# A change to a kernel

A Trainium2 kernel in raw Bass. Each change is traced through the code before it is run; then its result is given, and at the end why.

## The inputs

From the reference program:

~~~python
kernel_name = 'mk_vit_tower_d1_tok_img1024_r4_e47d9e'
~~~

The reference program's inputs, by name, type and shape:

~~~text
x: float32 [64, 3, 96, 96]
L0_tok_cls_token: float32 [1, 1, 256]
L0_tok_cls_pos_embedding: float32 [1, 1, 256]
L0_tok_ln1_g: float32 [768]
L0_tok_ln1_b: float32 [768]
L0_tok_W: float32 [768, 256]
L0_tok_bias: float32 [256]
L0_tok_ln2_g: float32 [256]
L0_tok_ln2_b: float32 [256]
L0_attn_Wqkv: float32 [256, 768]
L0_attn_bqkv: float32 [768]
L0_attn_Wout: float32 [256, 256]
L0_attn_bout: float32 [256]
L0_ffn_W1: float32 [1024, 256]
L0_ffn_b1: float32 [1024]
L0_ffn_W2: float32 [256, 1024]
L0_ffn_b2: float32 [256]
~~~

## The kernel

This version passes the check below. Parts that the changes do not touch are left out, as marked.

~~~python
from contextlib import ExitStack
import numpy as np
import concourse.bass as bass
from concourse import mybir
ALU = mybir.AluOpType
ACT = mybir.ActivationFunctionType
AX = mybir.AxisListType
F32 = mybir.dt.float32
BF16 = mybir.dt.bfloat16
B, CH, IMG, PS = 64, 3, 96, 16
HP = IMG // PS
TOK = HP * HP + 1
D = 256
NH, HD = 16, 16
F = 1024
PD = CH * PS * PS
KP = PD // 128
NT = B * TOK // 128
RL = B * TOK - 128 * NT
COLS = B * TOK
NP = B // 2
PW = 2 * TOK
K3 = 3 * TOK
SPAN = 64 + TOK
V3 = 3 * TOK
VW = HD + 1
HC = NH // 2
VROW = 2 * HC * VW
LAG = 9
HB = LAG - 2
# ... lines 31 to 48 left out
    hot = row[:, None] % TOK == np.arange(TOK)[None, :]
# ... lines 50 to 58 left out
FTAB = 128 + NH + 2 + 2 + 2 + TOK + D
NTAB = FTAB + 2 * (NT + 1) * HD
# ... lines 61 to 70 left out
def vit_block(nc, a, out):
    with ExitStack() as ctx:
# ... lines 73 to 76 left out
        tab = sb("tab", [128, NTAB])
        ident = tab[:, 0:128]
        vmask_o, pmask_o = 128, 128 + NH
        taken_o = pmask_o + 2
        patch_o, cls_o, hot_o, pe_o = taken_o + 2, taken_o + 3, taken_o + 4, taken_o + 4 + TOK
        cos_o, sin_o = FTAB, FTAB + (NT + 1) * HD
        w_in = sb("w_in", [128, KP, D])
        byp = sb("byp", [128, 2 * KP + 2])
        b1n, g1, b_v = byp[:, 0:KP], byp[:, KP:2 * KP], byp[:, 2 * KP:2 * KP + 2]
        wide = sb("wide", [128, 2 * D + F])
        g2, fb1, fb2 = wide[:, 0:D], wide[:, D:D + F], wide[:, D + F:2 * D + F]
        w_qk = sb("w_qk", [128, 2, 2 * D])
        w_v = sb("w_v", [128, 2, D])
        w_o = sb("w_o", [128, 2, D])
        w1t = sb("w1t", [128, 2, F], BF16)
        w2t = sb("w2t", [128, 8, D], BF16)
        pos_rows = sb("pos_rows", [K3, 5 * D], BF16)
        PE_ROWS, C_ROWS, QK_ROWS, O_ROWS = (0, D), (D, 2 * D), (2 * D, 4 * D), (4 * D, 5 * D)
        hot = sb("hot", [K3, COLS], BF16)
        onesf = sb("onesf", [128, 128])
        ones_c = sb("ones_c", [128, 1])
        nhalf = sb("nhalf", [128, 1])
# ... lines 99 to 107 left out
        qkT = sb("qkT", [128, 6, COLS])
        vsc = nc.dram_tensor("vsc", (COLS + 16, VROW), F32, kind="Internal").ap()
        def carve(region, layout):
            at, made = 0, []
# ... lines 112 to 125 left out
        w_raw, offs, brow, bhi, bres, bmid = carve(early, [
            ([KP, D], F32), ([7 * D], F32), ([2 * D], F32), ([5 * D], BF16), ([5 * D], F32), ([5 * D], BF16)])
        cls0, cls1, b2n, bfix, qko = (offs[0:K3, a * D:b * D] for a, b in ((0, 1), (1, 2), (2, 3), (3, 4), (4, 7)))
# ... lines 129 to 133 left out
        later = carve(pix[:, GPX:NT * PD], 2 * [
            ([NH, 64], F32), ([HC, 2, TOK], F32), ([NH], F32), ([NH], F32), ([2, 128], BF16), ([D], F32)]
            + 4 * [([D], F32)] + 4 * [([2, 2, HC * VW], F32)])
        pr, pT, mx, rec, nT, ob = zip(later[:6], later[6:12])
# ... lines 138 to 151 stand in the diff
        ).split()
        S = {n: sem(n) for n in names}
        ld_x = [sem(f"ld_x{t}") for t in range(NT + 1)]
        def cols(canvas, t, n):
            return canvas[:, :, bass.ds(128 * t, n)]
        def spread_row(v, n, parts=128):
            return bass.AP(v.tensor, v.offset, [[0, parts], [1, n]])
        def two(name, shape, dt=F32):
# ... lines 160 to 167 left out
        hnT = [sb(f"hnT{u}", [128, 2, 128]) for u in range(HB)]
        vt = two("vt", [128, 2, HC, VW])
# ... lines 170 to 172 left out
        def rows(t):
            return RL if isinstance(t, int) and t == NT else 128
        def war(eng, s, t, behind=2):
            if not isinstance(t, int) or t >= behind:
                eng.wait_ge(S[s], t - behind + 1)
        def apart(eng, s, n):
            eng.wait_ge(s, n)
            eng.sem_inc(S["apart"], 1)
        ps_xT = bass.AP(ps, 0, [[4096, 128], [128, KP], [1, 128]])
        def ps_y(u):
            return ps[:, 2 + u, 0:D]
# ... lines 184 to 198 stand in the diff
            return (PW * p + PW - 1) // 128 + 1
        ps_z = ps[:, 0, 0:D]
        ps_nT = ps[:, 1, 0:D].rearrange("p (k c) -> p k c", k=2)
        ps_f = bass.AP(ps, 1024, [[4096, 128], [1, F]])
        ps_n2T = bass.AP(ps, 2048, [[4096, 128], [128, 8], [1, 128]])
# ... lines 204 to 206 left out
        @block.sync
        def _(sp):
            def load_x(t):
                n = rows(t)
# ... lines 211 to 225 stand in the diff
                sp.wait_ge(S["v_evac"], t + 1)
                sp.dma_start(vsc[128 * t:128 * t + n, :], vt[t % 2][0:n, :, :, :].rearrange("p e g c -> p (e g c)")
                             ).then_inc(S[f"v_stored{t % 2}"], 16)
            def load_values(p):
                if p < 4:
                    sp.wait_ge(S["v_zero"], p + 1)
                else:
                    sp.wait_ge(S["o_ready"], p - 3)
                for e in range(2):
                    src = bass.AP(vsc.tensor, PW * p * VROW + e * HC * VW,
                                  [[VROW, 48], [TOK * VROW, 2], [1, HC * VW]])
                    sp.dma_start(vb[p % 4][64 * e:64 * e + 48, :, e, :], src).then_inc(S[f"vb{p % 4}"], 16)
            sp.wait_ge(S["x_norm"], 6)
            sp.dma_start(w1[:], a["W1"].rearrange("(k p) n -> p k n", p=128)).then_inc(S["ld_f1"], 16)
            sp.dma_start(w2[:], a["W2"].rearrange("(k p) n -> p k n", p=128)).then_inc(S["ld_f2"], 16)
            for t in range(NT):
                store_values(t)
            sp.wait_ge(S["v_stored0"], 16 * (NT // 2))
            sp.wait_ge(S["v_stored1"], 16 * (NT // 2))
# ... lines 245 to 247 left out
            sp.wait_ge(S["v_stored0"], 16 * (NT // 2 + 1))
# ... lines 249 to 251 left out
            for t in range(NT + 1):
                sp.wait_ge(S["e_out"], t + 1)
                n = rows(t)
                sp.dma_start(flat_out[128 * t:128 * t + n, :], ob[t % 2][0:n, :]).then_inc(S[f"stored{t % 2}"], 16)
            sp.wait_ge(S["stored0"], 16 * (NT // 2 + 1))
# ... lines 257 to 269 stand in the diff
                    mm = pe.matmul(ps[0:K3, 7, 0:D], bass.AP(byp, 2 * KP + k, [[2 * KP + 2, 128], [0, K3]]),
                                   w_o[:, k, :], start=(k == 0), stop=(k == 1))
                mm.then_inc(S["orow"], 1)
            def add_rows(dst, t, which, only=False):
                a0, a1 = which
                return pe.matmul(dst, hot[:, bass.ds(128 * t, rows(t))], pos_rows[:, a0:a1], start=only, stop=True)
            def turn_pixels(t):
                pe.wait_ge(S["x_norm"], t + 1)
                war(pe, "x_evac", t, 1)
                n = rows(t)
                for k in range(KP):
                    mm = pe.transpose(ps_xT[:, k, 0:n], xn[t % 2][0:n, 128 * k:128 * k + 128], ident[0:n, 0:n])
                mm.then_inc(S["x_turned"], 1)
            def patch_product(t):
# ... lines 284 to 297 stand in the diff
            def value_product(t):
                pe.wait_ge(S["h_canvas"], min(t + HB - 1, NT + 1))
                war(pe, "v_evac", t, 1)
                if t == 0:
                    pe.wait_ge(S["ld_v"], 16)
                n = rows(t)
                for k in range(2):
                    mm = pe.matmul(ps_v[0:n, :], hnT[t % HB][:, k, 0:n], w_v[:, k, :], start=(k == 0), stop=(k == 1))
                mm.then_inc(S["v_ready"], 1)
            def turn_h(t):
                pe.wait_ge(S["h_norm"], t + 1)
                war(pe, "h_canvas", t, 1)
                war(pe, "v_evac", t, HB)
                n = rows(t)
                for k in range(2):
                    mm = pe.transpose(ps_hT[:, k, 0:n], hn[t % 2][0:n, 128 * k:128 * k + 128], ident[0:n, 0:n])
# ... lines 314 to 327 stand in the diff
                n = rows(t)
                for k in range(4):
                    mm = pe.transpose(ps_qkT[:, k, 0:n], qa[t % 2][0:n, 128 * k:128 * k + 128], ident[0:n, 0:n])
                mm.then_inc(S["qk_turned"], 1)
            def weight_total():
# ... lines 333 to 338 stand in the diff
                if live(s - LAG - 2, NT + 1):
                    turn_qk(s - LAG - 2)
                if live(s - 1, NT + 1):
                    if s == 15:
                        weight_total()
                    patch_product(s - 1)
                if live(s, NT + 1):
                    turn_pixels(s)
                if live(s - LAG, NT + 1):
                    qk_product(s - LAG)
# ... lines 349 to 357 stand in the diff
                war(pe, "s_sub", p, 1)
                for c in range(2):
                    for r in range(4):
                        for i in range(2):
                            at0 = PW * p + TOK * i
                            rhs = bass.AP(qkT, qkT[32 * r:32 * r + 32, 2 + c, at0:at0 + TOK].offset,
                                          [[6 * COLS, 32], [2 * COLS, 2], [1, TOK]])
                            dst = ps[64 * i:64 * i + TOK, r, 2 * TOK * c:2 * TOK * c + 2 * TOK]
                            mm = pe.matmul(dst.rearrange("p (e t) -> p e t", e=2),
                                           qkT[32 * r:32 * r + 32, c, at0:at0 + TOK], rhs, start=True, stop=True)
                mm.then_inc(S["s_ready"], 1)
            def turn_probs(p, b):
                pe.wait_ge(S["s_exp"], p + 1)
                war(pe, f"p_evac{b}", p, 1)
                for g in range(4):
                    at0 = 2 * 64 * (4 * (b - 4) + g)
                    flat = pr[p % 2][0:SPAN, :, :].rearrange("p h t -> p (h t)")
# ... lines 375 to 421 stand in the diff
            pe.wait_ge(S["w_done"], 2)
            def out_product(t):
                pe.wait_ge(S["o_canvas"], min(NP, (128 * t + 127) // PW + 1))
                war(pe, "r_sum", t, 1)
# ... lines 426 to 428 left out
                add_rows(ps_z[0:n, :], t, O_ROWS).then_inc(S["z_ready"], 1)
            def turn_n(t):
# ... lines 431 to 433 left out
                for k in range(2):
                    mm = pe.transpose(ps_nT[:, k, 0:n], hn[t % 2][0:n, 128 * k:128 * k + 128], ident[0:n, 0:n])
                mm.then_inc(S["n_turned"], 1)
            def up(t):
# ... lines 438 to 440 left out
                for j in range(2):
                    for k in range(2):
                        mm = pe.matmul(ps_f[0:n, 512 * j:512 * j + 512], nT[t % 2][:, k, 0:n],
                                       w1t[:, k, 512 * j:512 * j + 512], start=(k == 0), stop=(k == 1))
                mm.then_inc(S["f_ready"], 1)
            def turn_hidden(t):
# ... lines 447 to 449 left out
                for k in range(8):
                    mm = pe.transpose(ps_n2T[:, k, 0:n], hd[t % 3][0:n, 128 * k:128 * k + 128], ident[0:n, 0:n])
                mm.then_inc(S["f_turned"], 1)
            def down(t):
# ... lines 454 to 456 left out
                for k in range(8):
                    mm = pe.matmul(ps_e(t % 2)[0:n, :], n2T[t % 2][:, k, 0:n], w2t[:, k, :], start=(k == 0),
                                   stop=(k == 7))
                mm.then_inc(S["e_ready"], 1)
# ... lines 461 to 471 left out
            attention_step(NP + 1)
            ffn_step(0)
            attention_step(NP + 2)
            for s in range(1, NT + 8):
# ... lines 476 to 486 stand in the diff
                v.wait_ge(ld_x[t], 16)
                n = rows(t)
                for j in range(2):
                    v.bn_stats(st[t % 2][0:n, j, :], ximg[0:n, t, PD // 2 * j:PD // 2 * (j + 1)]
                               ).then_inc(S["x_stat"], 1)
            def pixel_mean(t):
                v.wait_ge(S["x_stat"], 2 * t + 2)
                war(v, "x_nmr", t)
                n = rows(t)
                v.bn_aggr(mv[t % 2][0:n, 0, :], st[t % 2][0:n, 0:2, :]).then_inc(S["x_aggr"], 1)
            def pixel_var(t):
                v.wait_ge(S["x_aggr"], t + 1)
                war(v, "x_norm", t)
                n = rows(t)
                v.tensor_scalar(rs[t % 2][0:n, 0:1], mv[t % 2][0:n, 0, 1:2], EPS, None, ALU.add
                                ).then_inc(S["x_var"], 1)
            def y_stats(t):
                v.wait_ge(S["y_ready"], t + 1)
                n = rows(t)
                v.bn_stats(st[t % 2][0:n, 2, :], ps_y(t % 2)[0:n, :]).then_inc(S["y_stat"], 1)
# ... lines 507 to 519 left out
            def h_first(t):
# ... lines 521 to 524 left out
                v.scalar_tensor_tensor(out=h[0:n, t, :], in0=ymid[t % 2][0:n, :], scalar=rs[t % 2][0:n, 1:2],
                                       in1=ps_pos[0:n, :], op0=ALU.mult, op1=ALU.add).then_inc(S["h_ready"], 1)
# ... lines 527 to 540 left out
            def tcol(o):
                return tab[0:K3, o:o + 1]
            def leave_out(out, part, less, src):
                return v.scalar_tensor_tensor(out=out, in0=part, scalar=tcol(taken_o + less), in1=src,
                                              op0=ALU.mult, op1=ALU.add)
            qo, py = slice(2 * D, 5 * D), slice(0, 2 * D)
# ... lines 547 to 590 stand in the diff
                v.wait_ge(S["w_sc"], 1)
                v.reciprocal(wrc[:, :], wsc[:, :]).then_inc(S["w_rc"], 1)
            def patch_step(s):
                if live(s - 3, NT + 1):
                    h_mean(s - 3)
                if live(s - LAG - 1, NT + 1):
                    rotate_cos(s - LAG - 1)
                if live(s - 3, NT + 1):
                    h_var(s - 3)
                if live(s - LAG - 1, NT + 1):
                    rotate_sin(s - LAG - 1)
                if live(s - 2, NT + 1):
                    y_stats(s - 2)
                if s == 16:
                    weight_scales()
                if live(s + 1, NT + 1):
                    pixel_stats(s + 1)
                if live(s - 2, NT + 1):
                    y_mean(s - 2)
                if live(s + 1, NT + 1):
                    pixel_mean(s + 1)
                if live(s - 2, NT + 1):
                    y_var(s - 2)
                if live(s + 1, NT + 1):
                    pixel_var(s + 1)
                if live(s - 2, NT + 1):
# ... lines 617 to 627 stand in the diff
                v.tensor_reduce(mx[u][0:SPAN, :].rearrange("p (r h) -> p r h", r=4), ps_s, AX.X, ALU.max
                                ).then_inc(S["s_max"], 1)
                v.wait_ge(S["s_max"], p + 1)
                war(v, "p_turned5", p)
                v.tensor_tensor(pr[u][0:SPAN, :, 0:TOK].rearrange("p (r h) t -> p r h t", r=4), ps_s,
                                mx[u][0:SPAN, :].rearrange("p (r h) -> p r h", r=4).unsqueeze(3)
                                .to_broadcast([SPAN, 4, 4, TOK]), ALU.subtract).then_inc(S["s_sub"], 1)
            def normalise(p):
                u = p % 2
# ... lines 637 to 644 stand in the diff
            def attention_step(s):
                if live(s - 3, NP):
                    normalise(s - 3)
                if live(s, NP):
# ... lines 649 to 652 left out
            v.wait_ge(S["qk_rot"], NT + 1)
            v.memset(ps[:, 6, 0:NH * VW], 1.0).then_inc(S["a_init"], 1)
            attention_step(1)
            v.wait_ge(S["qk_canvas"], NT + 1)
            v.memset(ps[:, 7, 0:NH * VW], 1.0).then_inc(S["a_init"], 1)
            for s in range(2, NP + 3):
                attention_step(s)
            def residual(t):
                v.wait_ge(S["z_ready"], t + 1)
                n = rows(t)
                v.tensor_tensor(h[0:n, t, :], ps_z[0:n, :], h[0:n, t, :], ALU.add).then_inc(S["r_sum"], 1)
# ... lines 664 to 682 left out
            def step_size(x, c, t):
                v.wait_ge(S[f"{x}_amax"], t + 1)
                n = rows(t)
                v.tensor_scalar(sc[t % 8][0:n, c + 1:c + 2], sc[t % 8][0:n, c:c + 1], EPS, 1.0 / QB, ALU.max,
                                ALU.mult).then_inc(S[f"{x}_xs"], 1)
            def steps_per_unit(x, c, t):
                v.wait_ge(S[f"{x}_xs"], t + 1)
# ... lines 690 to 695 stand in the diff
                n = rows(t)
                v.scalar_tensor_tensor(out=hd[t % 3][0:n, :], in0=ps_f[0:n, :], scalar=sc[t % 8][0:n, 3:4],
                                       in1=fb1[0:n, :], op0=ALU.mult, op1=ALU.add).then_inc(S["f_sum"], 1)
            def finish(t):
# ... lines 700 to 706 left out
                v.scalar_tensor_tensor(out=ob[u][0:n, :], in0=ps_e(u)[0:n, :], scalar=sc[t % 8][0:n, 7:8],
                                       in1=h[0:n, t, :], op0=ALU.mult, op1=ALU.add).then_inc(S["e_out"], 1)
# ... lines 709 to 731 left out
                if live(s - 2, NT + 1):
                    step_size("r", 0, s - 2)
            for s in range(NT + 10):
                ffn_step(s)
# ... lines 736 to 746 stand in the diff
                act.wait_ge(S["x_nmr"], t + 1)
                war(act, "x_turned", t)
                n = rows(t)
                act.activation(xn[t % 2][0:n, :], ximg[0:n, t, :], ACT.Identity, bias=nmr[t % 2][0:n, 0:1],
                               scale=rs[t % 2][0:n, 0:1]).then_inc(S["x_norm"], 1)
            def pixels_out(t):
                act.wait_ge(S["x_turned"], t + 1)
                war(act, "y_ready", t)
                n = rows(t)
                act.activation(xT[t % 2][:, :, 0:n], ps_xT[:, :, 0:n], ACT.Copy).then_inc(S["x_evac"], 1)
            def h_normal(t):
# ... lines 758 to 760 left out
                act.activation(hn[t % 2][0:n, :], h[0:n, t, :], ACT.Identity, bias=nmr[t % 2][0:n, 1:2],
                               scale=rs[t % 2][0:n, 2:3]).then_inc(S["h_norm"], 1)
            def h_out(t):
# ... lines 764 to 766 left out
                act.activation(hnT[t % HB][:, :, 0:n], ps_hT[:, :, 0:n], ACT.Copy).then_inc(S["h_canvas"], 1)
# ... lines 768 to 778 left out
            def qk_out(t):
                act.wait_ge(S["qk_turned"], t + 1)
                if t == 0:
                    act.wait_ge(S["b_done"], 2)
                n = rows(t)
                at0 = 128 * t
                act.activation(qkT[:, 0:2, at0:at0 + n], ps_qkT[:, 0:2, 0:n], ACT.Copy)
                for e in range(2):
                    ins = act.activation(qkT[:, 2 + 2 * e:4 + 2 * e, at0:at0 + n], ps_qkT[:, 2:4, 0:n], ACT.Copy,
                                         scale=tab[:, pmask_o + e:pmask_o + e + 1])
                ins.then_inc(S["qk_canvas"], 1)
            def patch_step(s):
                if live(s, NT + 1):
                    pixels_normal(s)
                if live(s - 4, NT + 1):
                    h_out(s - 4)
                if live(s - LAG - 1, NT + 1):
                    values_out(s - LAG - 1)
                if live(s - 3, NT + 1):
                    h_normal(s - 3)
                if live(s - LAG - 2, NT + 1):
                    qk_out(s - LAG - 2)
# ... lines 801 to 835 stand in the diff
                g0 = 4 * (b - 4)
                act.activation(pT[p % 2][0:SPAN, g0:g0 + 4, :, :], ps_pT(b), ACT.Copy).then_inc(S[f"p_evac{b}"], 1)
            def exponentials(p):
                act.wait_ge(S["s_sub"], p + 1)
                x = pr[p % 2][0:SPAN, :, 0:TOK]
# ... lines 841 to 848 stand in the diff
                if live(s, NP):
                    exponentials(s)
            attention_step(0)
            patch_step(NT + LAG + 2)
# ... lines 853 to 856 left out
            def tokens_rounded(t):
                act.wait_ge(S["r_rc"], t + 1)
                n = rows(t)
                act.activation(hn[t % 2][0:n, :], hn[t % 2][0:n, :], ACT.Identity, bias=magic[0:n, :],
                               scale=sc[t % 8][0:n, 2:3]).then_inc(S["r_rnd"], 1)
# ... lines 862 to 871 left out
            def hidden_rounded(t):
                act.wait_ge(S["f_rc"], t + 1)
                n = rows(t)
                act.activation(hd[t % 3][0:n, :], hd[t % 3][0:n, :], ACT.Identity, bias=magic[0:n, :],
                               scale=sc[t % 8][0:n, 6:7]).then_inc(S["f_rnd"], 1)
# ... lines 877 to 890 left out
                    tokens_rounded(s)
                if live(s - 3, NT + 1):
                    hidden_out(s - 3)
            for s in range(NT + 4):
# ... lines 895 to 901 stand in the diff
                pool.tensor_tensor(rs[u][0:n, i:i + 1], rs[u][0:n, i:i + 1], nhalf[0:n, :], ALU.pow
                                   ).then_inc(S[done], 1)
            def add_rotated(t):
                u = t % 2
                pool.wait_ge(S["qk_rot"], t + 1)
                n = rows(t)
                pool.tensor_tensor(qa[u][0:n, :], qa[u][0:n, :], qb[u][0:n, :], ALU.add).then_inc(S["qk_sum"], 1)
            def shift(i, c, t, ready, done):
                pool.wait_ge(S[ready], t + 1)
                n = rows(t)
                pool.tensor_scalar(nmr[t % 2][0:n, i:i + 1], mv[t % 2][0:n, c, 0:1], rs[t % 2][0:n, c:c + 1], -1.0,
                                   ALU.mult, ALU.mult).then_inc(S[done], 1)
            def patch_step(s):
                if live(s - 3, NT + 1):
                    inverse_root(2, s - 3, (s - 3) % 2, "h_var", "h_rstd")
                    shift(1, 2, s - 3, "h_rstd", "h_nmr")
                if live(s - LAG - 1, NT + 1):
                    add_rotated(s - LAG - 1)
                if live(s - 2, NT + 1):
                    inverse_root(1, s - 2, s % 2, "y_var", "y_rstd")
# ... lines 922 to 944 stand in the diff
            def ternary(i, wf, wt):
                pool.wait_ge(S["w_rc"], 1)
                pool.tensor_scalar(wf[:, :, :], wf[:, :, :], wrc[:, i:i + 1], MAGIC, ALU.mult, ALU.add
                                   ).then_inc(S["w_q"], 1)
                pool.wait_ge(S["w_q"], 2 * i + 1)
                pool.tensor_scalar(wf[:, :, :], wf[:, :, :], -MAGIC, 1.0, ALU.add, ALU.mult).then_inc(S["w_q"], 1)
# ... lines 951 to 954 left out
            pool.wait_ge(S["ld_wide"], 16)
            def add_down_offset(t):
                pool.wait_ge(S["r_norm"], t + 1)
                n = rows(t)
                pool.tensor_tensor(h[0:n, t, :], h[0:n, t, :], fb2[0:n, :], ALU.add).then_inc(S["r_bias"], 1)
            def token_shift(t):
# ... lines 961 to 963 left out
                pool.tensor_scalar(nms[t % 2][0:n, :], mv[t % 2][0:n, 3, 0:1], rs[t % 2][0:n, 3:4], -1.0,
                                   ALU.mult, ALU.mult).then_inc(S["r_nmr"], 1)
# ... lines 966 to 1030 left out
~~~

## The check

Each version is built for the chip and then run in the instruction-level simulator with its race detector on. The run must end, and the outputs must be finite and agree with the reference within bounds. A version can fail by a data race, a semaphore race, a deadlock, NaN or inf, wrong values, a read of memory that it has not written, or a refusal by the build. The simulator fills memory that was never written with NaN and refuses most reads of bytes that still belong to an earlier tile.

## Change 1, to the kernel above

~~~diff
--- before.py
+++ after.py
@@ -138,14 +138,14 @@
         at, vb = later[12:16], later[16:20]
         ps = ctx.enter_context(nc.psum_tensor("ps", [128, 8, 512], F32))
         names = (
-            "apart ld_tab ld_rot ld_w ld_byp ld_offs ld_wide ld_qk ld_v ld_o ld_f1 ld_f2 "
+            "apart ld_tab ld_pe ld_rot ld_w0 ld_w1 ld_byp ld_offs ld_rows ld_g2 ld_wide ld_qk ld_v ld_o ld_f1 ld_f2 "
             "cset crow bmix b_hi b_res b_mid b_done wg_done hot_done "
             "x_stat x_aggr x_var x_rstd x_nmr x_norm x_turned x_evac y_ready pos_ready y_stat y_aggr y_var y_rstd y_mid h_ready "
             "h_stat h_aggr h_var h_rstd h_nmr h_norm h_turned h_canvas qk_ready qk_rot qk_sum qk_turned qk_canvas "
             "w_abs w_tot w_sc w_rc w_q w_done "
             "orow v_ready v_evac v_ones v_stored0 v_stored1 v_zero p_zero vb0 vb1 vb2 vb3 "
             "a_init s_ready s_max s_sub s_exp p_turned4 p_turned5 p_evac4 p_evac5 "
-            "o_ready o_rec o_norm o_turned4 o_turned5 o_canvas4 o_canvas "
+            "o_ready o_rec o_norm o_turned o_canvas "
             "m_set z_ready r_sum r_stat r_aggr r_var r_rstd r_nmr r_norm r_amax r_xs r_rc r_dsc r_rnd r_bias n_turned "
             "n_evac f_ready f_sum f_gelu f_amax f_xs f_rc f_dsc f_rnd f_turned f_evac e_ready e_out "
             "stored0 stored1"
@@ -184,15 +184,18 @@
         ps_pos = ps[:, 4, 0:D]
         ps_hT = ps[:, 5, 0:D].rearrange("p (k c) -> p k c", k=2)
         ps_v = ps[:, 5, D:2 * D]
-        ps_qk = ps[:, 6, :]
+        def qk_bank(t):
+            return 3 if t > NT - LAG + 1 and t % 2 else 6
+        def ps_qk(t):
+            return ps[:, qk_bank(t), :]
         ps_qkT = ps[:, 7, :].rearrange("p (k c) -> p k c", k=4)
         ps_s = bass.AP(ps, 0, [[4096, SPAN], [512, 4], [TOK, 4], [1, TOK]])
         ps_w = ps[:, 2, D:D + 2]
-        O_AT = 4 * SPAN
+        O_AT = NH * VW
         def ps_pT(b):
             return bass.AP(ps, 512 * b, [[4096, SPAN], [SPAN, 4], [64, 2], [1, TOK]])
-        def ps_aT(b):
-            return bass.AP(ps, 512 * b + O_AT, [[4096, 128], [64, 2], [1, TOK]])
+        def ps_aT(u):
+            return bass.AP(ps, 512 * (6 + u) + O_AT, [[4096, 128], [SPAN, 2], [64, 2], [1, TOK]])
         def ps_o(u):
             return ps[0:SPAN, 6 + u, 0:NH * VW].rearrange("p (h c) -> p h c", c=VW)
         def tiles_of(p):
@@ -211,15 +214,27 @@
                 sp.dma_start(ximg[0:n, t, :], a["x"][128 * t:128 * t + n, :]).then_inc(ld_x[t], 16)
             w_rows = a["W"].rearrange("(k p) n -> p k n", p=128)
             load_x(0)
-            sp.dma_start(w_raw[:, 0:3, :], w_rows[:, 0:3, :]).then_inc(S["ld_w"], 16)
-            sp.dma_start(offs[0:48, :], spread_row(a["offsets"], 7 * D, 48)).then_inc(S["ld_offs"], 16)
+            sp.dma_start(w_raw[:, 0:3, :], w_rows[:, 0:3, :]).then_inc(S["ld_w0"], 16)
+            sp.dma_start(w_raw[:, 3:6, :], w_rows[:, 3:6, :]).then_inc(S["ld_w1"], 16)
             load_x(1)
+            load_x(2)
+            sp.wait_ge(S["ld_offs"], 16)
+            load_x(3)
+            sp.dma_start(offs[:, 4 * D:7 * D], spread_row(a["offsets"][4 * D:7 * D], 3 * D, 128)).then_inc(S["ld_rows"], 16)
+            sp.dma_start(w_o[:], a["Wo"].rearrange("(k p) n -> p k n", p=128)).then_inc(S["ld_o"], 16)
+            sp.wait_ge(S["x_norm"], 1)
+            load_x(4)
             sp.dma_start(w_qk[:], a["Wqk"].rearrange("(k p) n -> p k n", p=128)).then_inc(S["ld_qk"], 16)
-            load_x(2)
-            sp.dma_start(w_o[:], a["Wo"].rearrange("(k p) n -> p k n", p=128)).then_inc(S["ld_o"], 16)
-            load_x(3)
+            sp.wait_ge(S["x_norm"], 2)
+            load_x(5)
             sp.dma_start(w_v[:], a["Wv"].rearrange("(k p) n -> p k n", p=128)).then_inc(S["ld_v"], 16)
-            for t in range(4, NT + 1):
+            sp.wait_ge(S["x_norm"], 3)
+            load_x(6)
+            sp.dma_start(tab[:, FTAB:NTAB], a["table"][:, FTAB:NTAB]).then_inc(S["ld_rot"], 16)
+            sp.wait_ge(S["x_norm"], 4)
+            load_x(7)
+            sp.dma_start(wide[:, D:2 * D + F], spread_row(a["rows"][D:2 * D + F], D + F)).then_inc(S["ld_wide"], 16)
+            for t in range(8, NT + 1):
                 load_x(t)
             def store_values(t):
                 n = 128 if t < NT else RL + 16
@@ -257,13 +272,15 @@
             sp.wait_ge(S["stored1"], 16 * (NT // 2))
         @block.tensor
         def _(pe):
-            pe.wait_ge(S["ld_w"], 32)
-            pe.wait_ge(S["ld_byp"], 16)
-            for k in range(KP):
-                mm = pe.matmul(ps[0:K3, 6, 0:D], bass.AP(byp, k, [[2 * KP + 2, 128], [0, K3]]), w_raw[:, k, :],
-                               start=(k == 0), stop=(k == KP - 1))
-            mm.then_inc(S["crow"], 1)
-            pe.wait_ge(S["ld_tab"], 16)
+            def patch_offset():
+                pe.wait_ge(S["ld_w0"], 16)
+                pe.wait_ge(S["ld_byp"], 16)
+                for k in range(KP):
+                    if k == 3:
+                        pe.wait_ge(S["ld_w1"], 16)
+                    mm = pe.matmul(ps[0:K3, 6, 0:D], bass.AP(byp, k, [[2 * KP + 2, 128], [0, K3]]), w_raw[:, k, :],
+                                   start=(k == 0), stop=(k == KP - 1))
+                mm.then_inc(S["crow"], 1)
             def out_offset():
                 pe.wait_ge(S["ld_o"], 16)
                 for k in range(2):
@@ -284,14 +301,16 @@
                 pe.wait_ge(S["x_evac"], t + 1)
                 war(pe, "y_mid", t)
                 if t == 0:
-                    pe.wait_ge(S["wg_done"], 1)
+                    pe.wait_ge(S["wg_done"], 2)
                 n, dst = rows(t), ps_y(t % 2)
                 for k in range(KP):
                     pe.matmul(dst[0:n, :], xT[t % 2][:, k, 0:n], w_in[:, k, :], start=(k == 0), stop=False)
-                if t == 0:
-                    pe.wait_ge(S["hot_done"], 1)
-                    pe.wait_ge(S["b_done"], 1)
-                add_rows(dst[0:n, :], t, C_ROWS).then_inc(S["y_ready"], 1)
+                if t >= 2:
+                    product_offset(t)
+            def product_offset(t):
+                if t >= 2:
+                    pe.wait_ge(S["hot_done"], min(t, 16))
+                add_rows(ps_y(t % 2)[0:rows(t), :], t, C_ROWS).then_inc(S["y_ready"], 1)
             def position_rows(t):
                 war(pe, "h_ready", t, 1)
                 add_rows(ps_pos[0:rows(t), :], t, PE_ROWS, only=True).then_inc(S["pos_ready"], 1)
@@ -314,14 +333,16 @@
                 mm.then_inc(S["h_turned"], 1)
             def qk_product(t):
                 pe.wait_ge(S["h_canvas"], t + 1)
-                war(pe, "qk_rot", t, 1)
+                war(pe, "qk_rot", t, 2 if t > NT - LAG + 1 else 1)
                 if t == 0:
                     pe.wait_ge(S["ld_qk"], 16)
                     pe.wait_ge(S["b_done"], 2)
-                n = rows(t)
+                if qk_bank(t) == 3:
+                    pe.wait_ge(S["y_mid"], NT)
+                n, dst = rows(t), ps_qk(t)
                 for k in range(2):
-                    pe.matmul(ps_qk[0:n, :], hnT[t % HB][:, k, 0:n], w_qk[:, k, :], start=(k == 0), stop=False)
-                add_rows(ps_qk[0:n, :], t, QK_ROWS).then_inc(S["qk_ready"], 1)
+                    pe.matmul(dst[0:n, :], hnT[t % HB][:, k, 0:n], w_qk[:, k, :], start=(k == 0), stop=False)
+                add_rows(dst[0:n, :], t, QK_ROWS).then_inc(S["qk_ready"], 1)
             def turn_qk(t):
                 pe.wait_ge(S["qk_sum"], t + 1)
                 war(pe, "qk_canvas", t, 1)
@@ -333,6 +354,13 @@
                 pe.wait_ge(S["w_abs"], 2)
                 pe.wait_ge(S["y_mid"], 13)
                 pe.matmul(ps_w, onesf[:, :], wabs[:, :], start=True, stop=True).then_inc(S["w_tot"], 1)
+            def early_step(s):
+                turn_pixels(s)
+                patch_product(s - 1)
+                if s == 5:
+                    out_offset()
+                position_rows(s - 2)
+                turn_h(s - 3)
             def patch_step(s):
                 if live(s - 2, NT + 1):
                     position_rows(s - 2)
@@ -349,9 +377,24 @@
                     value_product(s - LAG)
                 if live(s - 3, NT + 1):
                     turn_h(s - 3)
-                if s == 0:
-                    out_offset()
-            for s in range(NT + LAG + 1):
+            pe.wait_ge(S["cset"], 1)
+            for i in range(13):
+                pe.matmul(ps[:, 7, 0:128], onesf[:, :], onesf[:, :], start=True, stop=True)
+            patch_offset()
+            pe.wait_ge(S["ld_tab"], 16)
+            turn_pixels(0)
+            patch_product(0)
+            turn_pixels(1)
+            patch_product(1)
+            turn_pixels(2)
+            pe.wait_ge(S["hot_done"], 1)
+            pe.wait_ge(S["b_done"], 1)
+            product_offset(0)
+            product_offset(1)
+            position_rows(0)
+            for s in range(3, LAG):
+                early_step(s)
+            for s in range(LAG, NT + LAG + 1):
                 patch_step(s)
             def scores(p):
                 pe.wait_ge(S["qk_canvas"], tiles_of(p))
@@ -375,47 +418,48 @@
                     mm = pe.transpose(ps[0:SPAN, b, SPAN * g:SPAN * g + SPAN], flat[:, at0:at0 + SPAN],
                                       ident[0:SPAN, 0:SPAN])
                 mm.then_inc(S[f"p_turned{b}"], 1)
-            def turn_out(p, b):
+            def turn_out(p):
                 pe.wait_ge(S["o_norm"], p + 1)
-                pe.wait_ge(S[f"p_evac{b}"], min(p + 2, NP))
-                war(pe, "o_canvas4" if b == 4 else "o_canvas", p, 1)
-                m = b - 4
-                pe.transpose(ps[:, b, O_AT:O_AT + SPAN], at[p % 4][0:SPAN, 128 * m:128 * m + 128],
-                             ident[0:SPAN, 0:SPAN]).then_inc(S[f"o_turned{b}"], 1)
+                for m in range(2):
+                    at0 = O_AT + SPAN * m
+                    mm = pe.transpose(ps[:, 6 + p % 2, at0:at0 + SPAN], at[p % 4][0:SPAN, 128 * m:128 * m + 128],
+                                      ident[0:SPAN, 0:SPAN])
+                mm.then_inc(S["o_turned"], 1)
             def keep_warm(p):
-                war(pe, "o_norm", p)
-                pe.matmul(ps[:, 6 + p % 2, NH * VW:512], onesf[:, :], tab[:, 0:512 - NH * VW], start=True, stop=True)
+                pe.matmul(ps[:, 6 + p % 2, O_AT:512], onesf[:, :], tab[:, 0:512 - O_AT], start=True, stop=True)
             def attend(p):
+                war(pe, "o_canvas", p)
+                if p < 2:
+                    pe.wait_ge(S["a_init"], p + 1)
                 keep_warm(p)
                 pe.wait_ge(S["p_evac4"], p + 1)
                 pe.wait_ge(S["p_evac5"], p + 1)
                 pe.wait_ge(S[f"vb{p % 4}"], 32 * (p // 4 + 1))
                 for g in range(HC):
                     for i in range(2):
-                        rhs = vb[p % 4][0:SPAN, i, :, VW * g:VW * g + VW]
+                        rhs = vb[p % 4][:, i, :, VW * g:VW * g + VW]
                         dst = ps[64 * i:64 * i + TOK, 6 + p % 2, 2 * VW * g:2 * VW * g + 2 * VW]
-                        mm = pe.matmul(dst.rearrange("p (e c) -> p e c", e=2), pT[p % 2][0:SPAN, g, i, :], rhs,
+                        mm = pe.matmul(dst.rearrange("p (e c) -> p e c", e=2), pT[p % 2][:, g, i, :], rhs,
                                        start=True, stop=True)
                 mm.then_inc(S["o_ready"], 1)
             def attention_step(s):
                 if live(s, NP):
                     scores(s)
                 if live(s - 3, NP):
-                    turn_out(s - 3, 5)
-                    turn_out(s - 3, 4)
+                    turn_out(s - 3)
                 if live(s - 2, NP):
                     attend(s - 2)
                 if live(s - 1, NP):
                     turn_probs(s - 1, 4)
                     turn_probs(s - 1, 5)
             pe.wait_ge(S["y_mid"], NT + 1)
+            pe.wait_ge(S["qk_rot"], NT)
             attention_step(0)
             patch_step(NT + LAG + 1)
             pe.wait_ge(S["h_ready"], NT + 1)
             pe.wait_ge(S["v_evac"], NT + 1)
             attention_step(1)
             patch_step(NT + LAG + 2)
-            pe.wait_ge(S["a_init"], 2)
             for s in range(2, NP + 1):
                 attention_step(s)
             pe.wait_ge(S["ld_o"], 16)
@@ -476,11 +520,11 @@
                 ffn_step(s)
         @block.vector
         def _(v):
-            v.memset(onesf[:, :], 1.0)
+            v.memset(onesf[:, :], 1.0).then_inc(S["cset"], 1)
+            v.memset(nhalf[:, :], -0.5).then_inc(S["cset"], 1)
             v.memset(ones_c[:, :], 1.0)
             v.memset(less_magic[:, :], -MAGIC)
             v.memset(magic[:, :], MAGIC).then_inc(S["m_set"], 1)
-            v.memset(nhalf[:, :], -0.5).then_inc(S["cset"], 1)
             def htile(t):
                 return h[:, :, :].rearrange("p t d -> p (t d)")[:, bass.ds(D * t, D)]
             def pixel_stats(t):
@@ -547,44 +591,54 @@
             pixel_stats(0)
             pixel_mean(0)
             pixel_var(0)
+            v.wait_ge(S["ld_byp"], 16)
+            for half in range(2):
+                v.wait_ge(S[f"ld_w{half}"], 16)
+                for k in range(3 * half, 3 * half + 3):
+                    ins = v.tensor_scalar(w_in[:, k, :], w_raw[:, k, :], g1[:, k:k + 1], None, ALU.mult)
+                ins.then_inc(S["wg_done"], 1)
+            pixel_stats(1)
+            pixel_mean(1)
+            pixel_var(1)
             v.wait_ge(S["ld_tab"], 16)
-            v.wait_ge(S["ld_offs"], 32)
+            v.wait_ge(S["ld_offs"], 16)
             v.tensor_tensor(cls0, cls0, cls1, ALU.add).then_inc(S["bmix"], 1)
+            v.wait_ge(S["ld_pe"], 16)
             v.scalar_tensor_tensor(out=b2n, in0=b2n, scalar=tcol(patch_o), in1=tab[0:K3, pe_o:pe_o + D],
+                                   op0=ALU.mult, op1=ALU.add).then_inc(S["bmix"], 1)
+            v.wait_ge(S["bmix"], 2)
+            v.scalar_tensor_tensor(out=brow[0:K3, 0:D], in0=cls0, scalar=tcol(cls_o), in1=b2n,
                                    op0=ALU.mult, op1=ALU.add).then_inc(S["bmix"], 1)
             v.wait_ge(S["crow"], 1)
             v.tensor_tensor(bfix, ps[0:K3, 6, 0:D], bfix, ALU.add).then_inc(S["bmix"], 1)
-            v.wait_ge(S["bmix"], 2)
-            v.scalar_tensor_tensor(out=brow[0:K3, 0:D], in0=cls0, scalar=tcol(cls_o), in1=b2n,
-                                   op0=ALU.mult, op1=ALU.add).then_inc(S["bmix"], 1)
-            v.wait_ge(S["bmix"], 3)
+            v.wait_ge(S["bmix"], 4)
             v.tensor_scalar(brow[0:K3, D:2 * D], bfix, tcol(patch_o), None, ALU.mult).then_inc(S["bmix"], 1)
+            pixel_stats(2)
+            pixel_mean(2)
+            pixel_var(2)
             v.wait_ge(S["b_hi"], 1)
             leave_out(bres[0:K3, py], bhi[0:K3, py], 0, brow[0:K3, :]).then_inc(S["b_res"], 1)
             v.wait_ge(S["b_mid"], 1)
             leave_out(pos_rows[:, py], bmid[0:K3, py], 1, bres[0:K3, py]).then_inc(S["b_done"], 1)
-            v.wait_ge(S["orow"], 1)
-            v.tensor_tensor(qko[:, 2 * D:3 * D], ps[0:K3, 7, 0:D], qko[:, 2 * D:3 * D], ALU.add).then_inc(S["bmix"], 1)
-            v.wait_ge(S["b_hi"], 2)
-            leave_out(bres[0:K3, qo], bhi[0:K3, qo], 0, qko).then_inc(S["b_res"], 1)
             nh = 2 * NH
             def rotate_cos(t):
                 u = t % 2
                 v.wait_ge(S["qk_ready"], t + 1)
                 war(v, "qk_turned", t)
                 n = rows(t)
+                if t == 0:
+                    v.wait_ge(S["ld_rot"], 16)
                 cosb = bass.AP(tab, cos_o + HD * t, [[NTAB, n], [0, nh], [1, HD]])
                 v.tensor_tensor(qa[u][0:n, :].rearrange("p (h d) -> p h d", d=HD),
-                                ps_qk[0:n, :].rearrange("p (h d) -> p h d", d=HD), cosb, ALU.mult)
+                                ps_qk(t)[0:n, :].rearrange("p (h d) -> p h d", d=HD), cosb, ALU.mult)
             def rotate_sin(t):
                 u = t % 2
                 n = rows(t)
                 sinb = bass.AP(tab, sin_o + HD * t, [[NTAB, n], [0, nh], [HD // 2, 2], [1, HD // 2]])
-                turned = bass.AP(ps, 6 * 512 + 1, [[4096, n], [HD, nh], [-1, 2], [2, HD // 2]])
+                turned = bass.AP(ps, qk_bank(t) * 512 + 1, [[4096, n], [HD, nh], [-1, 2], [2, HD // 2]])
                 v.tensor_tensor(qb[u][0:n, :].rearrange("p (h a i) -> p h a i", a=2, i=HD // 2), turned, sinb,
                                 ALU.mult).then_inc(S["qk_rot"], 1)
-            v.wait_ge(S["ld_wide"], 16)
-            v.wait_ge(S["ld_rot"], 16)
+            v.wait_ge(S["ld_g2"], 16)
             def weight_scales():
                 v.wait_ge(S["w_tot"], 1)
                 v.tensor_scalar(wsc[:, :], ps_w, 1.0 / NW, EPS, ALU.mult, ALU.max).then_inc(S["w_sc"], 1)
@@ -617,11 +671,18 @@
                     y_centre(s - 2)
                     h_first(s - 2)
                     h_stats(s - 2)
-            patch_step(0)
-            v.wait_ge(S["b_mid"], 2)
-            leave_out(pos_rows[:, qo], bmid[0:K3, qo], 1, bres[0:K3, qo]).then_inc(S["b_done"], 1)
-            for s in range(1, NT + LAG + 1):
+            for s in range(2, NT + LAG + 1):
                 patch_step(s)
+                if s == 5:
+                    v.wait_ge(S["ld_rows"], 16)
+                    v.wait_ge(S["orow"], 1)
+                    v.tensor_tensor(qko[:, 2 * D:3 * D], ps[0:K3, 7, 0:D], qko[:, 2 * D:3 * D], ALU.add).then_inc(S["bmix"], 1)
+                if s == 6:
+                    v.wait_ge(S["b_hi"], 2)
+                    leave_out(bres[0:K3, qo], bhi[0:K3, qo], 0, qko).then_inc(S["b_res"], 1)
+                if s == 8:
+                    v.wait_ge(S["b_mid"], 2)
+                    leave_out(pos_rows[:, qo], bmid[0:K3, qo], 1, bres[0:K3, qo]).then_inc(S["b_done"], 1)
             def soften(p):
                 u = p % 2
                 v.wait_ge(S["s_ready"], p + 1)
@@ -637,8 +698,7 @@
                 v.wait_ge(S["o_ready"], p + 1)
                 v.reciprocal(rec[u][0:SPAN, :].unsqueeze(2), ps_o(u)[:, :, HD:VW]).then_inc(S["o_rec"], 1)
                 v.wait_ge(S["o_rec"], p + 1)
-                war(v, "o_turned4", p, 4)
-                war(v, "o_turned5", p, 4)
+                war(v, "o_turned", p, 4)
                 v.tensor_tensor(at[p % 4][0:SPAN, :].rearrange("p (h c) -> p h c", c=HD), ps_o(u)[:, :, 0:HD],
                                 rec[u][0:SPAN, :].unsqueeze(2).to_broadcast([SPAN, NH, HD]), ALU.mult
                                 ).then_inc(S["o_norm"], 1)
@@ -690,6 +750,8 @@
                 n = rows(t)
                 v.reciprocal(sc[t % 8][0:n, c + 2:c + 3], sc[t % 8][0:n, c + 1:c + 2]).then_inc(S[f"{x}_rc"], 1)
             def hidden_sum(t):
+                if t == 0:
+                    v.wait_ge(S["ld_wide"], 16)
                 v.wait_ge(S["f_ready"], t + 1)
                 v.wait_ge(S["r_dsc"], t + 1)
                 war(v, "f_turned", t, 3)
@@ -736,11 +798,10 @@
         @block.scalar
         def _(act):
             act.dma_start(byp[:], a["by_partition"]).then_inc(S["ld_byp"], 16)
-            act.dma_start(tab[:, 0:FTAB], a["table"][:, 0:FTAB]).then_inc(S["ld_tab"], 16)
-            act.dma_start(w_raw[:, 3:6, :], a["W"].rearrange("(k p) n -> p k n", p=128)[:, 3:6, :]).then_inc(S["ld_w"], 16)
-            act.dma_start(offs[48:112, :], spread_row(a["offsets"], 7 * D, 64)).then_inc(S["ld_offs"], 16)
-            act.dma_start(wide[:, :], spread_row(a["rows"], 2 * D + F)).then_inc(S["ld_wide"], 16)
-            act.dma_start(tab[:, FTAB:NTAB], a["table"][:, FTAB:NTAB]).then_inc(S["ld_rot"], 16)
+            act.dma_start(tab[:, 0:pe_o], a["table"][:, 0:pe_o]).then_inc(S["ld_tab"], 16)
+            act.dma_start(offs[0:K3, 0:4 * D], spread_row(a["offsets"][0:4 * D], 4 * D, K3)).then_inc(S["ld_offs"], 16)
+            act.dma_start(tab[:, pe_o:FTAB], a["table"][:, pe_o:FTAB]).then_inc(S["ld_pe"], 16)
+            act.dma_start(wide[:, 0:D], spread_row(a["rows"][0:D], D)).then_inc(S["ld_g2"], 16)
             act.preload_act_table(ACT.Exp)
             def pixels_normal(t):
                 act.wait_ge(ld_x[t], 16)
@@ -801,35 +862,35 @@
                 if live(s, NT + 1):
                     pixels_out(s)
             pixels_normal(0)
-            act.wait_ge(S["ld_w"], 32)
-            act.wait_ge(S["ld_byp"], 16)
-            for k in range(KP):
-                ins = act.activation(w_in[:, k, :], w_raw[:, k, :], ACT.Copy, scale=g1[:, k:k + 1])
-            ins.then_inc(S["wg_done"], 1)
+            pixels_normal(1)
             pixels_out(0)
             qo, py = slice(2 * D, 5 * D), slice(0, 2 * D)
             act.wait_ge(S["bmix"], 5)
             act.activation(bhi[0:K3, py], brow[0:K3, :], ACT.Copy).then_inc(S["b_hi"], 1)
             act.wait_ge(S["b_res"], 1)
             act.activation(bmid[0:K3, py], bres[0:K3, py], ACT.Copy).then_inc(S["b_mid"], 1)
-            act.wait_ge(S["bmix"], 6)
-            act.activation(bhi[0:K3, qo], qko, ACT.Copy).then_inc(S["b_hi"], 1)
-            act.wait_ge(S["b_res"], 2)
-            act.activation(bmid[0:K3, qo], bres[0:K3, qo], ACT.Copy).then_inc(S["b_mid"], 1)
-            for s in range(1, NT + LAG + 2):
+            pixels_normal(2)
+            pixels_out(1)
+            pixels_out(2)
+            for s in range(3, NT + LAG + 2):
                 patch_step(s)
-                if s == 10:
+                if s == 5:
+                    act.wait_ge(S["bmix"], 6)
+                    act.activation(bhi[0:K3, qo], qko, ACT.Copy).then_inc(S["b_hi"], 1)
+                if s == 7:
+                    act.wait_ge(S["b_res"], 2)
+                    act.activation(bmid[0:K3, qo], bres[0:K3, qo], ACT.Copy).then_inc(S["b_mid"], 1)
+                if s == 11:
                     act.wait_ge(S["ld_f1"], 16)
                     act.activation(w1t[:, :, :], w1[:, :, :], ACT.Abs, accum_out=wabs[:, 0:1]).then_inc(S["w_abs"], 1)
-                if s == 12:
+                if s == 13:
                     act.wait_ge(S["ld_f2"], 16)
                     act.activation(w2t[:, :, :], w2[:, :, :], ACT.Abs, accum_out=wabs[:, 1:2]).then_inc(S["w_abs"], 1)
-            def attended_out(p, b):
-                act.wait_ge(S[f"o_turned{b}"], p + 1)
-                act.wait_ge(S[f"p_turned{b}"], min(p + 3, NP))
+            def attended_out(p):
+                act.wait_ge(S["o_turned"], p + 1)
                 at0 = PW * p
-                act.activation(qkT[:, b - 4, at0:at0 + PW].rearrange("p (i t) -> p i t", i=2), ps_aT(b), ACT.Copy
-                               ).then_inc(S["o_canvas4" if b == 4 else "o_canvas"], 1)
+                act.activation(qkT[:, 0:2, at0:at0 + PW].rearrange("p m (i t) -> p m i t", i=2), ps_aT(p % 2), ACT.Copy
+                               ).then_inc(S["o_canvas"], 1)
             def probs_out(p, b):
                 act.wait_ge(S[f"p_turned{b}"], p + 1)
                 war(act, "o_ready", p)
@@ -841,8 +902,7 @@
                 act.activation(x, x, ACT.Exp, scale=HD ** -0.5).then_inc(S["s_exp"], 1)
             def attention_step(s):
                 if live(s - 3, NP):
-                    attended_out(s - 3, 4)
-                    attended_out(s - 3, 5)
+                    attended_out(s - 3)
                 if live(s - 1, NP):
                     probs_out(s - 1, 4)
                     probs_out(s - 1, 5)
@@ -895,7 +955,7 @@
                 ffn_step(s)
         @block.gpsimd
         def _(pool):
-            pool.wait_ge(S["cset"], 1)
+            pool.wait_ge(S["cset"], 2)
             def inverse_root(i, t, u, ready, done):
                 pool.wait_ge(S[ready], t + 1)
                 n = rows(t)
@@ -922,23 +982,32 @@
                 if live(s + 1, NT + 1):
                     inverse_root(0, s + 1, (s + 1) % 2, "x_var", "x_rstd")
                     shift(0, 0, s + 1, "x_rstd", "x_nmr")
-            inverse_root(0, 0, 0, "x_var", "x_rstd")
-            shift(0, 0, 0, "x_rstd", "x_nmr")
+            def hot_columns(b0, b1):
+                pool.tensor_scalar(hot[:, TOK * b0:TOK * b1].rearrange("p (b t) -> p b t", t=TOK),
+                                   bass.AP(tab, hot_o, [[NTAB, K3], [0, b1 - b0], [1, TOK]]), 1.0, None, ALU.mult
+                                   ).then_inc(S["hot_done"], 1)
+            for t in range(2):
+                inverse_root(0, t, t, "x_var", "x_rstd")
+                shift(0, 0, t, "x_rstd", "x_nmr")
             pool.wait_ge(S["ld_tab"], 16)
-            pool.tensor_scalar(hot[:, :].rearrange("p (b t) -> p b t", t=TOK),
-                               bass.AP(tab, hot_o, [[NTAB, K3], [0, B], [1, TOK]]), 1.0, None, ALU.mult
-                               ).then_inc(S["hot_done"], 1)
-            for u in range(2):
-                ins = pool.memset(vt[u][:, :, :, :], 1.0)
-            ins.then_inc(S["v_ones"], 1)
-            for s in range(NT + 3):
+            hot_columns(0, 7)
+            inverse_root(0, 2, 0, "x_var", "x_rstd")
+            shift(0, 0, 2, "x_rstd", "x_nmr")
+            for s in range(2, NT + 3):
+                if s <= 16:
+                    hot_columns(4 * s - 1, min(B, 4 * s + 3))
+                if s == 6:
+                    for u in range(2):
+                        ins = pool.memset(vt[u][:, :, :, :], 1.0)
+                    ins.then_inc(S["v_ones"], 1)
                 patch_step(s)
             pool.wait_ge(S["x_norm"], NT)
             for u in range(4):
                 pool.memset(vb[u][:, :, :, :], 0.0).then_inc(S["v_zero"], 1)
                 patch_step(NT + 3 + u)
             for u in range(2):
-                ins = pool.memset(pr[u][:, :, TOK:64], 0.0)
+                pool.memset(pr[u][:, :, TOK:64], 0.0)
+                ins = pool.memset(pT[u][96:128, :, :, :], 0.0)
             ins.then_inc(S["p_zero"], 1)
             for s in range(NT + 7, NT + LAG + 2):
                 patch_step(s)
~~~

### Trace

1. Hunks in order.
- names: adds ld_pe, ld_w0/1, ld_rows, ld_g2; merges o_turned, o_canvas.
- PSUM views: ps_qk(t) in bank 3 or 6; O_AT = 272; ps_aT moves to banks 6/7.
- SP loads: reordered; offs[:, 4D:7D] on 128 partitions; waits on ld_offs and x_norm.
- patch_offset: bank 6, crow.
- patch_product/product_offset: wg_done 2, hot_done per tile.
- qk_product: bank choice, war depth.
- early_step, and a PE prologue with 13 matmuls into bank 7.
- turn_out/keep_warm/attend: banks 6/7, 128-row pT and vb, changed waits.
- DVE: cset twice, w_in scaling, bmix order, rotate bank, later qko work, o_turned, ld_wide.
- ACT: split loads, prologue, attended_out.
- Pool: cset 2, hot in pieces, pT[96:128] zeroed.

2. Numbers: TOK=37, COLS=2368, NT=18, RL=64, NP=32, K3=111, SPAN=101, NT-LAG+1=10. Bank 3 serves qk for t=11,13,15,17. ps_aT ends at 272+101+64+37=474, turn_out at 474, both within 512.

3. Does the prologue deadlock? Vector: tile 0 stats, w_in, tile 1 stats (x_nmr war inactive for t<2), bmix 1..3, crow wait, bmix 4, 5. crow needs only cset and loads. pixel_mean(2) needs x_nmr≥1, pixel_var(2) x_norm≥1; Pool and ACT give these without dependence. ACT then runs pixels_out(0), b_hi, b_res wait; vector gives b_res after pixel_var(2). ld_x[2] is issued with no wait ahead. pixels_normal(2) needs x_nmr 3: Pool reaches it after hot_columns(0,7). PE turn_pixels(1) needs x_evac 1 (given), patch_product(1) needs x_evac 2, given after pixels_normal(2), which needs x_turned≥1. turn_pixels(2) needs x_norm 3, x_evac 2. pixels_out(2) needs y_ready 1, from product_offset(0) after b_done 1. The chain resolves.

4. Open groups: ps_y(0) in bank 2 and ps_y(1) in bank 3 are separate banks; transposes go to banks 0/1. No start flag clears the open sums.

5. Does hot coverage suffice? hot_done 1 covers columns to 259; tiles 0, 1 need 256. Count c≥2 comes from s=c and covers to 37·(4c+3). t=2: 407≥384. t=10: 1591≥1408. t=15: 2331≥2048. s=16 covers images 63..64, total 16; t≥16 waits 16. position_rows and qk add_rows follow product_offset of the same tile on PE. Pool at step s=t issues hot_columns before its own waits, and step t-1 needs y_var(t-3) and x_var(t), which do not need product_offset(t). Covered.

6. Later qko chain. out_offset at PE s=5 writes bank 7 after the warm-up matmuls, same engine; matmuls complete in order per the Trainium skill, "TensorE: Matmul & The Clock Gate". Vector after step 5 gives bmix 6. ACT after step 5 waits bmix 6: vector step 5 needs pos_ready(3), PE step 5, which needs x_norm 6 and x_evac 5, given in ACT steps 5 and 4. b_hi 2 follows. Vector after step 8 waits b_mid 2; ACT step 7 needs x_turned 8 and finishes; b_done 2 precedes qk_product(0) at s=9. Bank 7's next writer, turn_qk(0), follows qk_sum, after the vector read. qko reads are behind ld_rows via bmix 6. cls0..bfix use columns 0:4D under ld_offs. Bank 6 crow read is ordered through bmix→b_done 2. Closed.

7. SP waits x_norm 1..4 before load_x(4..7); x_norm 4 needs tile 3, loaded after ld_offs. ld_o is issued before these. w1/w2 wait x_norm 6, unchanged. No cycle.

8. Bank 3 for qk. qk_product(11) at s=20 waits `y_mid ≥ 18`, so tile 17's ps_y(1) reads are done; y_centre(17) runs at vector step 19. Tile 18 uses bank 2. Depth 2 for t≥11: t=11 waits qk_rot 10, writing bank 3, free. t=12 waits qk_rot 11, so tile 10's bank 6 reads are done. t=18 waits 17, tile 16. scores(0) writes banks 0–3 after `qk_rot ≥ 18`, covering tile 17. rotate(17) is vector step 27, in the loop; qk_product(18) at s=27. No deadlock.

9. a_init. Vector memsets bank 6 after qk_rot 19 and bank 7 after qk_canvas 19; attend(p<2) waits a_init p+1 before keep_warm. attend(0) in step 2 follows turn_qk(18). Closed.

10. Banks 6/7 in attention. PE step s: turn_out(s-3) writes bank 6+(s-3)%2, attend(s-2) the other one. attend(p) waits o_canvas p-1, so attended_out(p-2), same bank, is done; that implies o_turned(p-2), hence o_norm(p-2), replacing the removed war. turn_out(p) waits o_norm p+1, so vector reads of that bank are finished, and follows attend(p), which already waited out attended_out(p-2). attended_out(p) follows o_turned(p). normalise(p+2) follows attend(p+2). Cycle test: attend(s-2) needs attended_out(s-4), ACT step s-1, needing turn_out(s-4) at PE step s-1. Fine. keep_warm's start=True clears bits only; the memset 1.0 in the gap rows survives. attended_out overwrites qkT[0:2] of pair p, after scores(p) via o_turned. The merged o_canvas covers both halves for out_product.

11. Are the 128-row operands written? vb is zeroed whole; v_zero reaches PE through the load semaphore. pT rows 0:101 come from probs_out, 101:128 from the new memset of 96:128. Is the memset ordered before probs_out writes rows 96:101 and before attend reads? It carries p_zero on its last instruction, as the pr memsets did. The p_zero wait is in omitted lines. pr's zeros are read by turn_probs(0) over columns 37:64, so the passing code must order p_zero before turn_probs(0); probs_out follows p_turned, attend follows p_evac. Whether the increment on the last memset covers the earlier three rests on Pool's own completion; the earlier version used one increment for two memsets likewise, and each core runs its instructions in order, with an instruction completing when all eight cores are done (Trainium skill, "GPSIMD Engine Reference"). pT is carved from pix[:, GPX:], and the memset follows `x_norm ≥ NT`, as for vb. Lines of `carve` and `pix` are omitted; pr[u][:, ...] takes all 128 partitions. Start partition 96 with 32 partitions is quadrant-aligned. Zero times finite adds nothing.

12. Semaphores. cset: PE waits 1 (onesf), Pool waits 2; both increments come from vector in order. ld_w0/1, ld_offs, ld_rows each have one DMA. wg_done 2 covers both halves. ld_rot is waited at rotate_cos(0), ld_g2 before y_centre, ld_wide at hidden_sum(0) and in Pool. vmask/pmask lie under ld_tab, reaching ACT through bmix. v_ones moves to Pool s=6, before values_out(0) at ACT s=10. ones_c and less_magic now precede m_set and no longer cset; less_magic's readers are omitted. rs/nmr slot reuse for tile 2 is behind x_var 3, itself behind x_norm 1.

13. Aliasing: the `early` region's backing is omitted; its last use now moves to vector step 8, before b_done 2. Should it overlay qkT, qk_out(0) waits b_done 2; an overlay on w1/w2 (loaded after x_norm 6) cannot be judged from the printed lines.

14. Weighing. No certain fault appears. The riskiest new access is the three-engine use of banks 6/7, closed by `war(pe, "o_canvas", p)` and the o_norm wait; next is the pT memset, resting on the omitted p_zero wait. A race through unseen aliasing stays possible. The forecast is a pass.

Verdict before the run: it passes the check (chance of passing: 72 in 100).

### Result

The version failed with a data race.

~~~text
RaceCondition: Serialization hazard (Pool instruction with Q7 core 6 writing SBUF partitions 96-111 then Pool instruction with Q7 core 0 writing SBUF partitions 96-111): the earlier instruction is Pool instruction #138 and engine Pool is only synchronized with Pool instructions through #133 when the current instruction issues; two Q7 cores both reading, or both writing, the same 16 SBUF partitions at the same time can corrupt data and hang the Pool engine (seen on trn2 hardware). Make the Pool engine wait for the earlier instruction's completion before it issues the current one.
Earlier instruction:
I-6143 :  PL Memset out=[dt.float32@ximg_set+4645:[[14592, 128], [64, 16], [1, 27]]] mode=Const constant=0 
Current instruction:
I-6144 :  PL Memset out=[dt.float32@ximg_set+1406464:[[14592, 32], [1, 592]]] mode=Const constant=0 
~~~

## Trying a fix

The message names two Pool memsets on partitions 96-111 with no wait between them. The earlier, #138, starts at 4645 = 4608 + TOK, so it is `pr[0][:, :, TOK:64]`; from partition 0, core 6 serves partitions 96-111. The current one starts at 1406464 = 96 * 14592 + 5632, and 5632 = 4608 + 16 * 64, so it is the added `pT[0][96:128]`. Cores count from the operand's start, so core 0 serves partitions 96-111 there. Pool is synchronized only through #133. The same mismatch recurs with `pr[1]`, with `pT[1]` and possibly with the Pool work after them. The repair can keep each partition on one core, or add waits on both sides of each `pT` memset. Clearing all of `pT[u]` from partition 0 does the first at one line; `probs_out` later overwrites rows 0:101.

~~~diff
--- before.py
+++ after.py
@@ -1008,5 +1008,5 @@
             for u in range(2):
                 pool.memset(pr[u][:, :, TOK:64], 0.0)
-                ins = pool.memset(pT[u][96:128, :, :, :], 0.0)
+                ins = pool.memset(pT[u][:, :, :, :], 0.0)
             ins.then_inc(S["p_zero"], 1)
             for s in range(NT + 7, NT + LAG + 2):
~~~

All four memsets then start at partition 0, so core 6 serves partitions 96-111 in each, and the next `patch_step` keeps that mapping. Rows 101:128 stay zero for `attend`. The wider write lies in the same carved columns behind `x_norm`, and must precede `probs_out` just as rows 96:101 already had to, likely through a left-out `p_zero` wait. No space or count changes. A later fault, in the unseen aliasing or in attention, may still have been hidden. Chance of passing: 82 in 100.

The patched version passed the check.

The run confirms that one start partition for all four memsets clears the check; the patched version was not run on a chip. The patch cures the fault: each 16-partition group stays with one core, so no wait is needed. It keeps the whole change. What it gives up is small: `pT` rows 0:96 are zeroed although `probs_out` overwrites them. Mending `pT[u]` inside the loop covers both values of u, and no other printed place shows the slip.

## Why change 1 failed

The rule that decides is in the message: two Q7 cores must not both read, or both write, the same 16 partitions at once, whichever bytes they touch. The Trainium skill, "GPSIMD Engine Reference", adds that consecutive Pool instructions are no barrier between cores.

Before the change both `pr` memsets covered all 128 partitions, so each group stayed with one core and needed no wait. The message reports corruption and hangs on trn2.

The trace in hindsight. Step 11 reached the line and passed over it: "Start partition 96 with 32 partitions is quadrant-aligned." Alignment does not settle which core serves a partition. The step's "each core runs its instructions in order" keeps these two writes, whose bytes are disjoint, from colliding only when the same core makes both. The earlier version's two memsets, on which it leaned, had equal partition ranges.

The printed loop shows the difference: a `[:, ...]` memset directly followed by a `[96:128, ...]` memset, and for u=1 the reverse order as well. Comparing the neighbours' start partitions would have raised the question.

Step 14's "No certain fault appears" is false, since the fault stands in the printed loop. It ranked this memset second and for another reason, the p_zero wait. The counts in steps 2, 5 and 8 recount correctly. The trace's open doubts, aliasing and the p_zero wait, concern lines that the patched version shares, and it passed.

To carry over. When a change adds a Pool compute instruction or moves its start partition, compare it with the Pool instructions before and after it. If both read, or both write, the same 16-partition group from different start partitions, so that different cores serve it, with no semaphore wait or explicit drain between them, the checker reports a race even when the bytes are disjoint.
